# A change to a kernel

A Trainium2 kernel in raw Bass. Each change is traced through the code before it is run; then its result is given, and at the end why.

## The inputs

From the reference program:

~~~python
kernel_name = 'mk_xattn_seq_d1_seqx_r4_59fe81'
~~~

The reference program's inputs, by name, type and shape:

~~~text
x: float32 [2, 1024, 256]
ctx_1024: float32 [2, 77, 256]
L0_xattn_Wq_s: float32 [16, 256, 16]
L0_xattn_bq_s: float32 [16, 16]
L0_xattn_Wk_s: float32 [16, 256, 16]
L0_xattn_bk_s: float32 [16, 16]
L0_xattn_Wv_s: float32 [16, 256, 16]
L0_xattn_bv_s: float32 [16, 16]
L0_xattn_W1: float32 [256, 256]
L0_xattn_b1: float32 [256]
L0_xattn_g1: float32 [256]
L0_xattn_be1: float32 [256]
L0_xattn_Wq_c: float32 [16, 256, 16]
L0_xattn_bq_c: float32 [16, 16]
L0_xattn_Wk_c: float32 [16, 256, 16]
L0_xattn_bk_c: float32 [16, 16]
L0_xattn_Wv_c: float32 [16, 256, 16]
L0_xattn_bv_c: float32 [16, 16]
L0_xattn_W2: float32 [256, 256]
L0_xattn_b2: float32 [256]
L0_xattn_g2: float32 [256]
L0_xattn_be2: float32 [256]
L0_xattn_g3: float32 [256]
L0_xattn_be3: float32 [256]
L0_xattn_Wf1: float32 [256, 1024]
L0_xattn_bf1: float32 [1024]
L0_xattn_Wf2: float32 [1024, 256]
L0_xattn_bf2: float32 [256]
~~~

## The kernel

This version passes the check below. Parts that the changes do not touch are left out, as marked.

~~~python
from contextlib import ExitStack
import concourse.bass as bass
from concourse import mybir
ALU = mybir.AluOpType
ACT = mybir.ActivationFunctionType
AX = mybir.AxisListType
F32 = mybir.dt.float32
F32R = mybir.dt.float32r
BF16 = mybir.dt.bfloat16
P = 128
B, T, C, H, D = 2, 1024, 256, 16, 16
S_CTX = 77
FF = 4 * C
EPS = 1e-5
HI, LO = 0, 1
PASSES = [(HI, HI), (HI, LO), (LO, HI)]
KC = C // P
CHUNK = 512
CT = CHUNK // P
NCH = B * T // CHUNK
TILES = T // P
GH = 4
NG = B * H // GH
GW = GH * D
PARTS = 3
QP = [0, 0, 0, 1, 1, 2]
KP = [0, 1, 2, 0, 1, 0]
ROWS = D * len(QP)
ROWS_S = ROWS + PARTS
SCALE = float(D) ** 0.5
NEG = -1e30
BANK = 512
M_BANKS = 3
S_BANKS = 3
P_SLOTS = 3
BQ_S, BK_S, BQ_C, BK_C, G1, BE1, G2, BE2, G3, BE3, BF1 = 0, 2, 4, 6, 8, 10, 12, 14, 16, 18, 20
NCOLS = 20 + FF // P
BV_S, B1, BV_C, B2, BF2 = range(5)
W1, WQ_C, W2 = 0, C, 2 * C
COPY_AT = 1
class Attention:
    def __init__(self, causal, keys, buffers, lead, gap, rows):
        self.causal, self.keys, self.nb = causal, keys, buffers
        self.kt = -(-keys // P)
        self.kp = min(P, keys)
        self.steps = []
        for tiles in ([[0], [1], [2], [3], [4, 5], [6, 7]] if causal else [[0]]):
            off, pieces = 0, []
            for i in tiles:
                w = T - i * P if causal else T
                pieces.append((i, T - w, w, off))
                off += w
            self.steps.append((pieces, off))
        self.n_steps = len(self.steps)
        self.units = [(ui, h, k) for ui, (_, width) in enumerate(self.steps)
                      for h in range(GH) for k in range(-(-width // BANK))]
        self.chunks = []
        for t in range(TILES):
            keys_t = (t + 1) * P if causal else keys
            for s in range(0, keys_t, BANK):
                w = min(BANK, keys_t - s)
                nh = min(BANK // w, GH)
                self.chunks += [(t, h, nh, s, w) for h in range(0, GH, nh)]
        if causal:
            ends = [max(u for u, (ui, _, _) in enumerate(self.units) if ui == step) for step in (2, 3, 4, 5)]
            self.moves = dict(zip(("loaded", "inverted", "spread", "divided"), ((1, u) for u in ends)))
            self.moves["copied"] = (1, GH * 2 + COPY_AT)
        else:
            self.moves = {"copied": (2, 1), "loaded": (2, 4), "inverted": (2, 7), "spread": (3, 3), "divided": (3, 7)}
        self.order(lead, gap, rows)
    def order(self, lead, gap, rows):
        def spread(costs):
            total, at, out = sum(costs), 0.0, []
            for c in costs:
                out.append(at / total)
                at += c
            return out
        unit_at = spread([self.unit_width(u) + BANK for u in range(len(self.units))])
        chunk_at = spread([nh * w + 64 for _, _, nh, _, w in self.chunks])
        stream = [(g + chunk_at[c], ("chunk", g, c)) for g in range(NG) for c in range(len(self.chunks))]
        stream += [(g + 1 + gap, ("shift", g)) for g in range(NG)]
        for n, (first, second, normed) in enumerate(rows):
            stream += [(first + lead, ("rows", n, 0)), (second + lead, ("rows", n, 1)), (normed + lead, ("norm", n))]
        stream.sort(key=lambda e: e[0])
        self.pe, self.uses = [], []
        def use(what):
            if what[0] == "norm":
                self.pe.append(what)
                return
            self.pe.append(("m", len(self.uses)))
            self.uses.append(what)
        for g in range(NG):
            for u, (ui, h, k) in enumerate(self.units):
                while stream and stream[0][0] <= g + unit_at[u] + lead:
                    use(stream.pop(0)[1])
                self.pe.append(("score", g, u))
                if u + 1 == len(self.units) or self.units[u + 1][0] != ui:
                    if ui:
                        self.pe.append(("product", g, ui - 1))
                    elif g:
                        self.pe.append(("product", g - 1, self.n_steps - 1))
        for _, what in stream:
            use(what)
        self.pe.append(("product", NG - 1, self.n_steps - 1))
        self.use_at = {what: i for i, what in enumerate(self.uses)}
    def unit_width(self, u):
        ui, _, k = self.units[u]
        return min(BANK, self.steps[ui][1] - k * BANK)
    def unit_index(self, g, ui):
        return g * len(self.units) + sum(u[0] < ui for u in self.units)
    def behind(self, what, g, u):
        lag, unit = self.moves[what]
        return g - lag if g >= lag and u == unit else None
    def left(self, what):
        return range(NG - self.moves[what][0], NG)
    def step_end(self, g, u):
        ui = self.units[u][0]
        return ui if u + 1 == len(self.units) or self.units[u + 1][0] != ui else None
    def masks(self, g, ui):
        return self.kt * g + sum(len(pieces) for pieces, _ in self.steps[:ui + 1])
    def probs_slot(self, g, ui):
        return (self.n_steps * g + ui) % P_SLOTS
SELF = Attention(True, T, buffers=3, lead=1.35, gap=0.12, rows=[(6.8, 6.9, 7.15), (7.3, 7.4, 7.6)])
CROSS = Attention(False, S_CTX, buffers=5, lead=2.3, gap=0.5, rows=[(6.9, 7.0, 7.45), (7.5, 7.6, 7.99)])
SELF_EARLY = [14, 18, 22, 26, 30, 36, 44]
CROSS_EARLY = [12, 16]
def at_least(eng, sem, value):
    if not isinstance(value, int) or value > 0:
        eng.wait_ge(sem, value)
def build(nc, x, w_qkv, w_ctx, w_mid, w_f1, w_f2, ctx_t, cols, rows, out):
    x_d = x.rearrange("b t c -> (b t) c").rearrange("(n p) c -> p n c", p=P)
    out_d = out.rearrange("b t c -> (b t) c").rearrange("(n p) c -> p n c", p=P)
    q_dram = nc.dram_tensor("q_parts", (PARTS, NG, GW, T), BF16).ap()
    k_dram = nc.dram_tensor("k_parts", (PARTS, NG, GW, T), BF16).ap()
    qc_dram = nc.dram_tensor("qc_parts", (PARTS, NG, GW, T), BF16).ap()
    heads_dram = nc.dram_tensor("heads", (2, NG, GH, 2 * D, T), F32).ap()
    recip_dram = nc.dram_tensor("recip_rows", (2, NG // 2, 2 * GH, T), F32).ap()
    kc_dram = nc.dram_tensor("kc_parts", (PARTS, NG, GW, S_CTX), BF16).ap()
    with ExitStack() as ctx:
        def sb(name, shape, dt=F32):
            return ctx.enter_context(nc.sbuf_tensor(name, shape, dt))
        def sem(name):
            return ctx.enter_context(nc.semaphore(name))
# ... lines 144 to 153 left out
        recips = sb("recips", [P, T])
        sums = sb("sums", [P, 2 * GH * T // P])
        n_qkv, n_ctx = KC * 3 * C, KC * 2 * C
        wqkv = arena_h[:, 0:n_qkv].rearrange("p (k n) -> p k n", k=KC)
        wctx = arena_h[:, n_qkv:n_qkv + n_ctx].rearrange("p (k n) -> p k n", k=KC)
        ctxt = arena_h[:, n_qkv + n_ctx:n_qkv + n_ctx + KC * B * S_CTX].rearrange("p (k n) -> p k n", k=KC)
        with ExitStack() as self_only:
            arena_v = self_only.enter_context(nc.sbuf_tensor("arena_v", [P, NG * TILES * GW], F32))
# ... lines 162 to 168 left out
        wf1r = (wf1_high[:, :, :], wf1_low[:, :, :])
        v_group = sb("v_group", [P, 3, TILES, GH, 32])
        out_t = sb("out_t", [P, T])
        max_a = sb("max_a", [P, 2, GH, TILES])
        max_b = sb("max_b", [P, 2, GH, 4])
        neg_m = sb("neg_m", [P, GH * TILES])
        neg_r = sb("neg_r", [P, GH * TILES])
        shift = sb("shift", [P, PARTS, GH * TILES], BF16)
# ... lines 177 to 183 left out
        with ExitStack() as attention_only:
            stacks = attention_only.enter_context(nc.sbuf_tensor("stacks", [ROWS_S, 6, GH, T], BF16))
            arena_p = attention_only.enter_context(nc.sbuf_tensor("arena_p", [P, P_SLOTS * GH * T], F32))
# ... lines 187 to 195 left out
        def scratch(*shape):
            n = 1
            for s in shape:
                n *= s
            a = arena_p[:, at[0]:at[0] + n]
            at[0] += n
            names = "abcd"[:len(shape)]
            if len(shape) == 1:
                return a
            return a.rearrange("p (" + " ".join(names) + ") -> p " + " ".join(names),
                               **{k: s for k, s in zip(names, shape)})
# ... lines 207 to 209 left out
        ps = ctx.enter_context(nc.psum_tensor("ps", [P, 8, 512], F32))
        acc = ps[:, 6:8, :].rearrange("p b (j c) -> p (b j) c", c=C)
        out_region = ps[:, 6:8, :].rearrange("p b n -> p (b n)")
        def m_bank(use):
            return ps[:, S_BANKS + use % M_BANKS, :]
# ... lines 215 to 231 left out
            def __init__(self, pre, a):
                s = lambda name: sem(f"{pre}_{name}")
                self.q_in = [s(f"q_in{p}") for p in range(a.nb)]
                self.k_in = s("k_in")
                self.shift_in = [s(f"shift_in{p}") for p in range(a.nb)]
                self.v_set = s("v_set")
                self.max_full, self.max_read = s("max_full"), s("max_read")
                self.maxima = s("maxima")
                self.shift_step = s("shift_step")
                self.scores, self.exps = s("scores"), s("exps")
                self.masked = s("masked")
                self.pv = s("pv")
                self.out_copied = s("out_copied")
                self.heads_stored = s("heads_stored")
                self.heads_in = s("heads_in")
                self.recips_done = s("recips_done")
                self.recips_stored, self.recips_in = s("recips_stored"), s("recips_in")
                self.heads_done = s("heads_done")
        S1, S2 = Sems("self", SELF), Sems("cross", CROSS)
# ... lines 251 to 256 left out
        U_KC, U_QC, U_H = 4 * NCH, 4 * NCH + 2, 4 * NCH + 2 + 2 * NCH
# ... lines 258 to 273 left out
        def parts_landed(u):
            return 16 * sum(2 if U_KC <= v < U_QC else 1 for v in range(u % 4, u + 1, 4))
        def unit_bank(u):
            if u < U_KC:
                return (2, 6, 7, 2)[u % 4]
            return (2, 6)[u % 2] if u < U_H else 2 + u % 4
        block = ctx.enter_context(nc.Block())
        @block.sync
        def _(sp):
# ... lines 283 to 293 left out
            def store_parts(u):
                width, _, dsts = split_unit(u)
                sp.wait_ge(split_p, u + 1)
                for dst, c0, w in dsts:
                    sp.dma_start(dst, parts[:, u % 4, :, c0:c0 + w]).then_inc(parts_out[u % 4], 16)
            def load_blocks(src, dst, which, gs, arrived):
                for blk in range(len(QP)):
                    sp.dma_start(dst[blk * D:(blk + 1) * D],
                                 src[which[blk], gs, :, :].rearrange("g (h d) t -> d (g h) t", d=D))\
                        .then_inc(arrived, 16)
            def load_stacks(a, s, g):
                par = g % a.nb
                at_least(sp, s.scores, len(a.units) * (g - a.nb + 1))
                load_blocks(q_dram if a.causal else qc_dram, q_stack[:, par, :, :], QP, slice(g, g + 1), s.q_in[par])
                if a.causal:
                    load_blocks(k_dram, k_self[:, par, :, :], KP, slice(g, g + 1), s.q_in[par])
            def attention(a, s, lo, hi=None):
                def load_shift(g):
                    sp.wait_ge(s.max_read, a.use_at["shift", g] + 1)
                    for k in range(PARTS):
                        n = GH * TILES
                        dst = q_stack[ROWS + k:ROWS + k + 1, g % a.nb, :, :]
                        sp.dma_start(dst.rearrange("o h (i t) -> o (h i) t", t=P), shift_t[k * n:(k + 1) * n, :])\
                            .then_inc(s.shift_in[g % a.nb], 16)
                def load_heads(g):
                    if g % 2 == 0:
                        return
                    sp.wait_ge(s.heads_stored, 16 * (g + 1))
                    at_least(sp, s.heads_done, g // 2)
                    src = heads_dram[0 if a.causal else 1, g - 1:g + 1].rearrange("g h r t -> (g h) r t")
                    sp.dma_start(sums[:, :], src[:, D, :].rearrange("h (s c) -> h s c", c=sums.shape[1]))\
                        .then_inc(s.heads_in, 16)
                    sp.dma_start(heads_out[:, g // 2, :], src[:, 0:D, :]).then_inc(s.heads_in, 16)
                def store_recips(g):
                    if g % 2 == 0:
                        return
                    sp.wait_ge(s.recips_done, g // 2 + 1)
                    dst = recip_dram[0 if a.causal else 1, g // 2]
                    sp.dma_start(dst.rearrange("h (s c) -> (h s) c", c=sums.shape[1]), sums[:, :])\
                        .then_inc(s.recips_stored, 16)
                def spread_recips(g):
                    if g % 2 == 0:
                        return
                    dst = recip_dram[0 if a.causal else 1, g // 2]
                    sp.wait_ge(s.recips_stored, 16 * (g // 2 + 1))
                    at_least(sp, s.heads_done, g // 2)
                    sp.dma_start(recips[:, :], dst.rearrange("h (o t) -> h o t", o=1).to_broadcast([2 * GH, D, T]))\
                        .then_inc(s.recips_in, 16)
                for op, *what in a.pe[lo:hi]:
                    if op == "m" and a.uses[what[0]][0] == "shift":
                        load_shift(a.uses[what[0]][1])
                    if op == "score" and a.behind("loaded", *what) is not None:
                        load_heads(a.behind("loaded", *what))
                    if op == "score" and a.behind("inverted", *what) is not None:
                        store_recips(a.behind("inverted", *what))
                    if op == "score" and a.behind("spread", *what) is not None:
                        spread_recips(a.behind("spread", *what))
                    if a.causal and op == "score" and what[0] == NG - 1 and a.step_end(*what) == 1:
                        sp.wait_ge(S1.v_set, NG)
                        sp.dma_start(wf1, w_f1.rearrange("(k p) n -> p k n", p=P)).then_inc(ff_in, 16)
                        sp.dma_start(wf2, w_f2.rearrange("(k p) n -> p k n", p=P)).then_inc(ff_in, 16)
                    if op == "score" and what[1] + 1 == len(a.units):
                        if what[0] + a.nb < NG:
                            load_stacks(a, s, what[0] + a.nb)
                        if a.causal and what[0] == NG - 3:
                            sp.wait_ge(S1.scores, len(a.units) * (NG - 2))
                            load_blocks(kc_dram, k_ctx.rearrange("p g h t -> p (g h) t"), KP, slice(0, NG), S2.k_in)
                if hi is None:
                    for g in range(NG):
                        if g in a.left("loaded"):
                            load_heads(g)
                        if g in a.left("inverted"):
                            store_recips(g)
                        if g in a.left("spread"):
                            spread_recips(g)
            def wait_parts(units):
                for slot in range(4):
                    sp.wait_ge(parts_out[slot], parts_landed(max(u for u in range(units) if u % 4 == slot)))
            for u in range(U_QC):
                if u == 2 * NCH:
                    wait_parts(2 * NCH)
                    load_stacks(SELF, S1, 0)
                if u == 3 * NCH:
                    load_stacks(SELF, S1, 1)
                store_parts(u)
            load_stacks(SELF, S1, 2)
            wait_parts(U_QC)
            attention(SELF, S1, 0)
            for n in range(NCH):
                if n == NCH - 1:
                    attention(CROSS, S2, 0, CROSS_EARLY[-1])
                store_parts(U_QC + 2 * n)
                store_parts(U_QC + 2 * n + 1)
                if n == 1:
                    wait_parts(U_QC + NCH)
                if n >= 1 and n < NCH - 1:
                    load_stacks(CROSS, S2, 2 * n - 2)
                    load_stacks(CROSS, S2, 2 * n - 1)
            wait_parts(U_H)
            load_stacks(CROSS, S2, 4)
            attention(CROSS, S2, CROSS_EARLY[-1])
            for n in range(NCH):
                for half in range(2):
# ... lines 397 to 401 left out
        def _(pool):
            c = [0]
            def made(ins, n=1):
                ins.then_inc(consts, 1)
                c[0] += 1
# ... lines 407 to 416 left out
            def ln_root(k):
                pool.wait_ge(ln_var, k + 1)
                pool.tensor_scalar(veps[:, k % 2, :], mean_var[:, k % 2, :, 1], EPS, None, ALU.add)\
                    .then_inc(ln_veps, 1)
                pool.wait_ge(ln_veps, k + 1)
                pool.tensor_tensor(rstd[:, k % 2, :], veps[:, k % 2, :], neghalf[:, :], ALU.pow)\
                    .then_inc(ln_rstd, 1)
            def add_bias(k):
                n = k % NCH
                r = (B1, B2, BF2)[k // NCH]
                pool.wait_ge(ln_done, CT * (k + 1))
                if k == 0:
                    pool.wait_ge(row_in, 16)
                for j in range(CT):
                    xt = xs[:, n * CT + j, :]
                    ins = pool.tensor_tensor(xt, xt, row[:, r, :], ALU.add)
                ins.then_inc(bias_added, 1)
            def third_parts(*units):
                for u in units:
                    width, _, _ = split_unit(u)
                    p = parts[:, u % 4, :, 0:width]
                    pool.wait_ge(split_v, 2 * u + 2)
                    pool.tensor_tensor(p[:, 2, :], rest[:, u % 2, 0:width], p[:, 1, :], ALU.subtract)\
                        .then_inc(split_p, 1)
            def weight_halves(high, low, w, done):
                pool.tensor_copy(high, w).then_inc(done, 1)
                pool.wait_ge(done, 1)
                pool.tensor_tensor(low, w, high, ALU.subtract).then_inc(done, 1)
            def attention(a, s, lo=0, hi=None):
                def set_v(g):
                    pool.wait_ge(acc_read, 2 * a_at["v", 1 + 2 * (g // (NG // B))] + 2 if a.causal
                                 else 2 * a_at["vc", 0] + 2)
                    if a.causal:
                        at_least(pool, s.pv, a.n_steps * (g - 2))
                        src = v_self[:, g, :, :].rearrange("p i (h d) -> p i h d", d=D)
                        dst = v_group[:, g % 3, :, :, 0:D]
                    else:
                        src = v_ctx[:, :, :].rearrange("p g (h d) -> p g h d", d=D)
                        dst = v_group[0:S_CTX, 0, :, :, 0:D]
                    pool.tensor_copy(dst, src).then_inc(s.v_set, 1)
                def split_shift(g):
                    pool.wait_ge(s.maxima, g + 1)
                    m = max_a[:, g % 2, :, :].rearrange("p h i -> p (h i)")
                    base = 5 * g
                    pool.tensor_scalar(neg_m[:, :], m, -1.0, None, ALU.mult).then_inc(s.shift_step, 1)
                    pool.wait_ge(s.shift_step, base + 1)
                    pool.tensor_copy(shift[:, 0, :], neg_m[:, :]).then_inc(s.shift_step, 1)
                    pool.wait_ge(s.shift_step, base + 2)
                    pool.tensor_tensor(neg_r[:, :], neg_m[:, :], shift[:, 0, :], ALU.subtract)\
                        .then_inc(s.shift_step, 1)
                    pool.wait_ge(s.shift_step, base + 3)
                    pool.tensor_copy(shift[:, 1, :], neg_r[:, :]).then_inc(s.shift_step, 1)
                    pool.wait_ge(s.shift_step, base + 4)
                    pool.tensor_tensor(shift[:, 2, :], neg_r[:, :], shift[:, 1, :], ALU.subtract)\
                        .then_inc(s.shift_step, 1)
                def mask(g, ui):
                    pool.wait_ge(s.exps, a.unit_index(g, ui + 1))
                    for i, q0, w, off in a.steps[ui][0]:
                        blk = probs[:, a.probs_slot(g, ui), :, off:off + P]
                        pool.affine_select(out=blk, in_=blk, compare_op=ALU.is_ge, fill=0.0, base=0,
                                           pattern=[[0, GH], [1, P]], channel_multiplier=-1).then_inc(s.masked, 1)
                if lo == 0:
                    set_v(0)
                for op, *what in a.pe[lo:hi]:
                    if op == "m" and a.uses[what[0]] == ("chunk", a.uses[what[0]][1], len(a.chunks) - 1):
                        g = a.uses[what[0]][1]
                        split_shift(g)
                        if not a.causal and g in (NG - 5, NG - 4):
                            add_bias(NCH + 2 + g - (NG - 5))
                        if not a.causal and g == NG - 1:
                            pool.wait_ge(ff_in, 32)
                            weight_halves(*wf1r, wf1, wf1_halves)
                    if op == "norm":
                        ln_root((NCH if a.causal else 2 * NCH) + what[0])
                    if op == "score" and a.causal and a.step_end(*what) is not None:
                        mask(what[0], a.step_end(*what))
                        if a.step_end(*what) == 0 and what[0] + 1 < NG:
                            set_v(what[0] + 1)
# ... lines 495 to 518 left out
            attention(CROSS, S2, CROSS_EARLY[1])
            pool.wait_ge(S2.pv, CROSS.n_steps * NG)
            weight_halves(wf2r[:, HI], wf2r[:, LO], wf2, wf2_halves)
            add_bias(2 * NCH)
# ... lines 523 to 527 left out
        def _(act):
            def copy_norm(k):
                i, p = k, k % 2
                gcol, bcol = ((G1, BE1), (G2, BE2), (G3, BE3))[k // NCH]
                for kc in range(KC):
                    act.wait_ge(tp_full, 2 * i + kc + 1)
                    if kc == 0 and 2 <= k < NCH:
                        act.wait_ge(acc_full, 2 * a_at["v", k - 2] + 2)
                    if kc == 0 and NCH + 2 <= k < 2 * NCH:
                        act.wait_ge(ring_full, U_QC + 2 * (k - NCH - 2) + 2)
                    if kc == 0 and 2 * NCH + 2 <= k:
                        act.wait_ge(ring_full, U_H + 8 * (k - 2 * NCH - 2) + 8)
                        act.wait_ge(xn_low, KC * (k - 2 * NCH - 1))
                    if k >= 2 * NCH:
                        nc.scalar.activation(xn_r[:, HI, p, kc, :], ps[:, kc, :], ACT.Identity,
                                             scale=col[:, gcol + kc:gcol + kc + 1],
                                             bias=col[:, bcol + kc:bcol + kc + 1]).then_inc(xn_full, 1)
                    nc.scalar.activation(xn_t[:, p, kc, :], ps[:, kc, :], ACT.Identity,
                                         scale=col[:, gcol + kc:gcol + kc + 1],
                                         bias=col[:, bcol + kc:bcol + kc + 1]).then_inc(tp_read, 1)
            def split(u):
                width, c, _ = split_unit(u)
                src = ps[:, unit_bank(u), 0:width]
                act.wait_ge(ring_full, u + 1)
                at_least(act, split_v, 2 * (u - 2) + 1)
                nc.scalar.activation(full[:, u % 2, 0:width], src, ACT.Identity, bias=col[:, c:c + 1])\
                    .then_inc(split_a, 1)
                if u >= 4:
                    act.wait_ge(parts_out[u % 4], parts_landed(u - 4))
                nc.scalar.activation(parts[:, u % 4, 0, 0:width], src, ACT.Identity, bias=col[:, c:c + 1])\
                    .then_inc(split_a, 1)
            def attention(a, s):
                def exp(g, u):
                    ui, h, k = a.units[u]
                    unit, width = len(a.units) * g + u, a.unit_width(u)
                    if u == 0 or a.units[u - 1][0] != ui:
                        at_least(act, s.pv, a.n_steps * g + ui - P_SLOTS + 1)
                    act.wait_ge(s.scores, unit + 1)
                    nc.scalar.activation(probs[0:a.kp, a.probs_slot(g, ui), h, k * BANK:k * BANK + width],
                                         ps[0:a.kp, unit % S_BANKS, 0:width], ACT.Exp, scale=SCALE)\
                        .then_inc(s.exps, 1)
                def copy_out(g):
                    act.wait_ge(s.pv, a.n_steps * (g + 1))
                    at_least(act, s.heads_stored, 16 * g)
                    nc.scalar.activation(out_t[:, :], out_region, ACT.Copy).then_inc(s.out_copied, 1)
                def store_out(g):
                    act.wait_ge(s.out_copied, g + 1)
                    act.dma_start(heads_dram[0 if a.causal else 1, g].rearrange("h r t -> (h r) t"), out_t[:, :])\
                        .then_inc(s.heads_stored, 16)
                copied = None
                for op, *what in a.pe:
                    if op == "score":
                        exp(*what)
                        if copied is not None:
                            store_out(copied)
                            copied = None
                    if op == "score" and a.behind("copied", *what) is not None:
                        copied = a.behind("copied", *what)
                        copy_out(copied)
                for g in a.left("copied"):
                    copy_out(g)
                    store_out(g)
            act.wait_ge(col_in, 16)
            for k in range(NCH):
                copy_norm(k)
                if k:
                    for u in range(4):
                        split(4 * (k - 1) + u)
            for u in range(4):
                split(4 * (NCH - 1) + u)
            for u in range(2):
                split(U_KC + u)
            act.wait_ge(split_p, U_QC)
            act.wait_ge(acc_full, 2 * a_at["vc", 0] + 2)
            act.wait_ge(tp_full, 2 * NCH)
            attention(SELF, S1)
            copy_norm(NCH)
            copy_norm(NCH + 1)
            for n in range(NCH):
                if n >= 2:
                    copy_norm(NCH + n)
                for u in range(2):
                    split(U_QC + 2 * n + u)
            act.wait_ge(split_p, U_H)
            act.wait_ge(ring_full, U_H)
            attention(CROSS, S2)
            def hidden(n):
                if n:
                    act.wait_ge(acc_full, 2 * a_at["f", n - 1] + 2)
                for f in range(FF // P):
                    u = U_H + n * (FF // P) + f
                    act.wait_ge(ring_full, u + 1)
                    nc.scalar.activation(hid_r[:, HI, f, :], ps[:, 2 + u % 4, :], ACT.Relu,
                                         bias=col[:, BF1 + f:BF1 + f + 1]).then_inc(hid_full, 1)
                    at_least(act, hid_low, u - U_H - 1)
                    nc.scalar.activation(full[:, u % 2, :], ps[:, 2 + u % 4, :], ACT.Relu,
                                         bias=col[:, BF1 + f:BF1 + f + 1]).then_inc(hid_done, 1)
            for n in range(NCH):
                copy_norm(2 * NCH + n)
                hidden(n)
        @block.tensor
        def _(pe):
            def turn_norm(k):
                i, p = k, k % 2
                pe.wait_ge(ln_done, CT * (k + 1))
                for kc in range(KC):
                    at_least(pe, tp_read, 2 * (i - 1) + kc + 1)
                    for j in range(CT):
                        ins = nc.tensor.transpose(ps[:, kc, j * P:(j + 1) * P], xn[:, p, j, kc * P:(kc + 1) * P],
                                                  identf[:, :])
                    ins.then_inc(tp_full, 1)
            def ring_free(u):
                if u < U_KC:
                    n, c = divmod(u, 4)
                    if c in (1, 2) and n:
                        pe.wait_ge(acc_read, 2 * a_at["v", n - 1] + c)
                    elif c == 3 or c == 0 and n:
                        pe.wait_ge(split_a, 2 * (u - 3 if c else u - 1) + 2)
                elif u < U_QC:
                    if u == U_KC:
                        pe.wait_ge(split_a, 2 * U_KC)
                    else:
                        pe.wait_ge(acc_read, 2 * a_at["v", NCH - 1] + 1)
                elif u < U_H:
                    n, hh = divmod(u - U_QC, 2)
                    if hh and n >= 2:
                        pe.wait_ge(acc_read, 2 * a_at["w", 2 * NCH - 1] + 1)
                    if n:
# ... lines 656 to 658 left out
            def project(u, k, weights, rhs, width):
                ring_free(u)
                for kc in range(KC):
                    ins = nc.tensor.matmul(ps[:, unit_bank(u), 0:width], weights(kc), rhs(kc),
                                           start=(kc == 0), stop=(kc == KC - 1))
                ins.then_inc(ring_full, 1)
            def rows_product(key, lhs_t, rhs, n_k):
                i = a_at[key]
                for half in range(2):
                    at_least(pe, acc_read, 2 * (i - 1) + half + 1)
                    if key[0] == "v":
                        pe.wait_ge(split_a, 2 * (4 * key[1] + 1 + half) + 2)
                    if half == 0 and key == ("w", NCH + 2):
                        pe.wait_ge(split_a, 2 * (U_QC + 3) + 2)
                    for j in (2 * half, 2 * half + 1):
# ... lines 674 to 677 left out
            def qkv(n):
                p = n % 2
                if n == 0:
                    pe.wait_ge(wqkv_in, 16)
                pe.wait_ge(tp_read, 2 * n + 2)
                for s in range(4):
                    project(4 * n + s, n, lambda kc: wqkv[:, kc, s * P:(s + 1) * P],
                            lambda kc: xn_t[:, p, kc, :], CHUNK)
                    if n == NCH - 1:
                        attention(SELF, S1, SELF_EARLY[s], SELF_EARLY[s + 1])
                rows_product(("v", n), lambda k, j: xn_t[:, p, k, j * P:(j + 1) * P],
                             lambda k: wqkv[:, k, 2 * C:3 * C], KC)
            def context():
# ... lines 691 to 697 left out
                for b in range(B):
# ... lines 699 to 701 left out
                    ins.then_inc(acc_full, 1)
            def attention(a, s, lo, hi=None):
                def k_rows(n, g, h, lo, hi):
                    return (k_self[0:n, g % a.nb, h, lo:hi] if a.causal else k_ctx[0:n, g, h, lo:hi])
# ... lines 706 to 721 left out
                def shift_rows(use, g):
                    pe.wait_ge(s.shift_step, 5 * (g + 1))
                    dst = m_bank(use).bitcast(BF16)[0:PARTS * GH * TILES, 0:P]
                    return nc.tensor.transpose(dst, shift[:, :, :].rearrange("p a b -> p (a b)"), identb[:, :])
                def rows(use, n, half):
                    pe.wait_ge(s.heads_done, KC)
                    if a.causal and n == 0:
                        pe.wait_ge(mid_in, 16)
                    w0 = W1 if a.causal else W2
                    for j in range(2):
                        t0 = n * CHUNK + (2 * half + j) * P
                        for kc in range(KC):
                            ins = nc.tensor.matmul(m_bank(use)[:, j * C:(j + 1) * C], heads_out[:, kc, t0:t0 + P],
                                                   wmid[:, kc, w0:w0 + C], start=(kc == 0), stop=(kc == KC - 1))
                    return ins
                def score(g, u):
                    ui, h, k = a.units[u]
                    unit = len(a.units) * g + u
# ... lines 740 to 751 left out
                def product(g, ui):
# ... lines 753 to 756 left out
                    if ui == 0:
                        pe.wait_ge(s.v_set, g + 1 if a.causal else 1)
                        at_least(pe, s.out_copied, g)
                    slot = a.probs_slot(g, ui)
                    for i, q0, w, off in a.steps[ui][0]:
                        for bank in range(2):
# ... lines 763 to 766 left out
                            for h in range(GH):
                                v = v_group[0:a.kp, g % 3, i, h, :] if a.causal else v_group[0:a.kp, 0, g, h, :]
                                o = off + lo - q0
                                ins = nc.tensor.matmul(out_region[32 * h:32 * h + 32, lo:hi], v,
                                                       probs[0:a.kp, slot, h, o:o + hi - lo],
                                                       start=(i == 0), stop=last, skip_group_check=True)
                    ins.then_inc(s.pv, 1)
                for op, *what in a.pe[lo:hi]:
                    if op == "score":
                        score(*what)
                    elif op == "product":
                        product(*what)
# ... lines 779 to 785 left out
            for k in range(NCH):
                turn_norm(k)
                if k:
                    qkv(k - 1)
            attention(SELF, S1, 0, SELF_EARLY[0])
            qkv(NCH - 1)
            attention(SELF, S1, SELF_EARLY[4], SELF_EARLY[5])
            context()
            attention(SELF, S1, SELF_EARLY[5], SELF_EARLY[6])
            pe.wait_ge(split_a, 2 * U_QC)
            pe.wait_ge(acc_read, 2 * a_at["vc", 0] + 2)
            pe.wait_ge(consts, 9)
            attention(SELF, S1, SELF_EARLY[6])
            pe.wait_ge(S1.max_read, len(SELF.uses))
            pe.wait_ge(S1.exps, NG * len(SELF.units))
            def heads_product(k, s, w0):
                b, t0 = k % NCH // 2, k % 2 * CHUNK
                pe.wait_ge(s.heads_done, KC * (b + 1))
                rows_product(("w", k), lambda kc, j: heads_out[:, KC * b + kc, t0 + j * P:t0 + (j + 1) * P],
                             lambda kc: wmid[:, kc, w0:w0 + C], KC)
            def qc(n):
                k = NCH + n
                pe.wait_ge(tp_read, 2 * k + 2)
                for hh in range(2):
                    project(U_QC + 2 * n + hh, k, lambda kc: wmid[:, kc, WQ_C + hh * P:WQ_C + (hh + 1) * P],
                            lambda kc: xn_t[:, k % 2, kc, :], CHUNK)
            turn_norm(NCH)
            turn_norm(NCH + 1)
            pe.wait_ge(S1.out_copied, NG)
            qc(0)
            qc(1)
            heads_product(NCH + 2, S1, W1)
            heads_product(NCH + 3, S1, W1)
            turn_norm(NCH + 2)
            qc(2)
            attention(CROSS, S2, 0, CROSS_EARLY[0])
            turn_norm(NCH + 3)
            attention(CROSS, S2, CROSS_EARLY[0], CROSS_EARLY[1])
            qc(3)
            pe.wait_ge(split_a, 2 * U_H)
            attention(CROSS, S2, CROSS_EARLY[1])
            pe.wait_ge(S2.exps, NG * len(CROSS.units))
            pe.wait_ge(S2.max_read, len(CROSS.uses))
            pe.wait_ge(wf1_halves, 2)
            def feed_out(n):
                pe.wait_ge(hid_low, (FF // P) * (n + 1))
                if n == 0:
                    pe.wait_ge(wf2_halves, 2)
                    pe.wait_ge(S2.out_copied, NG)
                terms = [(k, hw, hx) for k in range(FF // P) for hx, hw in PASSES]
                rows_product(("f", n), lambda t, j: hid_r[:, terms[t][2], terms[t][0], j * P:(j + 1) * P],
                             lambda t: wf2r[:, terms[t][1], terms[t][0], :], len(terms))
            def hidden(n):
                k = 2 * NCH + n
                pe.wait_ge(xn_low, KC * (n + 1))
                for f in range(FF // P):
                    u = U_H + n * (FF // P) + f
                    ring_free(u)
                    terms = [(kc, hw, hx) for kc in range(KC) for hw, hx in PASSES]
                    for i, (kc, hw, hx) in enumerate(terms):
                        ins = nc.tensor.matmul(ps[:, 2 + u % 4, :], wf1r[hw][:, kc, f * P:(f + 1) * P],
                                               xn_r[:, hx, k % 2, kc, :], start=(i == 0),
                                               stop=(i == len(terms) - 1))
                    ins.then_inc(ring_full, 1)
            turn_norm(2 * NCH)
            for n in range(NCH):
                hidden(n)
                if n + 1 < NCH:
                    turn_norm(2 * NCH + n + 1)
                feed_out(n)
                if n + 2 < NCH:
                    heads_product(2 * NCH + n + 2, S2, W2)
        @block.vector
        def _(dve):
            def ln_sums(k):
                n, p = k % NCH, k % 2
                at_least(dve, ln_var, k)
                at_least(dve, ln_done, CT * (k - 1))
                for j in range(CT):
                    nc.vector.bn_stats(stats[:, j, :], xs[:, n * CT + j, :]).then_inc(ln_stats, 1)
                dve.wait_ge(ln_stats, CT * (k + 1))
                for j in range(CT):
                    ins = nc.vector.bn_aggr(mean_var[:, p, j, :], stats[:, j, :])
                ins.then_inc(ln_var, 1)
            def ln_apply(k):
                n, p = k % NCH, k % 2
                dve.wait_ge(ln_rstd, k + 1)
                if 2 <= k < NCH or NCH + 2 <= k < 2 * NCH or 2 * NCH + 2 <= k:
                    dve.wait_ge(tp_full, 2 * (k - 2) + 2)
                for j in range(CT):
                    nc.vector.tensor_scalar(xn[:, p, j, :], xs[:, n * CT + j, :], mean_var[:, p, j, 0:1],
                                            rstd[:, p, j:j + 1], ALU.subtract, ALU.mult).then_inc(ln_done, 1)
            def split(u):
                width, _, _ = split_unit(u)
                p, f = parts[:, u % 4, :, 0:width], full[:, u % 2, 0:width]
                r = rest[:, u % 2, 0:width]
                dve.wait_ge(split_a, 2 * u + 2)
                at_least(dve, split_p, u - 1)
                nc.vector.tensor_tensor(r, f, p[:, 0, :], ALU.subtract).then_inc(split_v, 1)
                dve.wait_ge(split_v, 2 * u + 1)
                nc.vector.tensor_copy(p[:, 1, :], r).then_inc(split_v, 1)
            def add_v(n):
                b, i0 = n // 2, (n % 2) * CT
                for half in range(2):
                    dve.wait_ge(acc_full, 2 * a_at["v", n] + half + 1)
                    for j in (2 * half, 2 * half + 1):
                        dst = v_self[:, 4 * b:4 * b + 4, i0 + j, :]
                        ins = nc.vector.tensor_tensor(dst, acc[:, j, :].rearrange("p (g c) -> p g c", g=4),
                                                      row[:, BV_S, :].rearrange("p (g c) -> p g c", g=4), ALU.add)
                    ins.then_inc(acc_read, 1)
            def add_half(bank, n, half):
                xt = xs[:, n * CT + 2 * half:n * CT + 2 * half + 2, :]
                return nc.vector.tensor_tensor(xt, bank, xt, ALU.add)
            def add_rows(key, n, bias_k):
                i = a_at[key]
                dve.wait_ge(bias_added, bias_k + 1)
                for half in range(2):
                    dve.wait_ge(acc_full, 2 * i + half + 1)
                    add_half(acc[:, 2 * half:2 * half + 2, :], n, half).then_inc(acc_read, 1)
                dve.wait_ge(acc_read, 2 * i + 2)
            def attention(a, s, lo, hi=None):
                def chunk(use, g, c):
                    t, h0, nh, s0, w = a.chunks[c]
                    p = g % 2
                    if c == 0:
                        at_least(dve, s.shift_step, 5 * (g - 2) + 1)
                        at_least(dve, s.maxima, g - 1)
                    dst = max_b[:, p, h0:h0 + nh, t - 4:t - 3] if s0 else max_a[:, p, h0:h0 + nh, t:t + 1]
                    nc.vector.tensor_reduce(dst, m_bank(use)[:, 0:nh * w].rearrange("p (h w) -> p h w", h=nh),
                                            AX.X, ALU.max).then_inc(s.max_read, 1)
                    if c + 1 == len(a.chunks):
                        dve.wait_ge(s.max_read, use + 1)
                        late = max_a[:, p, :, 4:8]
                        nc.vector.tensor_tensor(late, late, max_b[:, p, :, :] if a.causal else late, ALU.max)\
                            .then_inc(s.maxima, 1)
                def shift_rows(use, g):
                    if g:
                        dve.wait_ge(s.shift_in[(g - 1) % a.nb], 16 * PARTS * ((g - 1) // a.nb + 1))
                    src = m_bank(use).bitcast(BF16)[0:PARTS * GH * TILES, 0:P]
                    nc.vector.tensor_copy(shift_t[:, :], src).then_inc(s.max_read, 1)
                def rows(use, n, half):
                    norm = (NCH if a.causal else 2 * NCH) + n
                    dve.wait_ge(bias_added, norm - NCH + 1)
                    add_half(m_bank(use).rearrange("p (j c) -> p j c", c=C), n, half).then_inc(s.max_read, 1)
                    if half:
                        dve.wait_ge(s.max_read, use + 1)
                        ln_sums(norm)
                def invert_sums(g):
                    if g % 2 == 0:
                        return
                    dve.wait_ge(s.heads_in, 32 * (g // 2 + 1))
                    nc.vector.reciprocal(sums[:, :], sums[:, :]).then_inc(s.recips_done, 1)
                def divide_heads(g):
                    if g % 2 == 0:
                        return
                    dve.wait_ge(s.recips_in, 16 * (g // 2 + 1))
                    o = heads_out[:, g // 2, :]
                    nc.vector.tensor_tensor(o, o, recips[:, :], ALU.mult).then_inc(s.heads_done, 1)
                for op, *what in a.pe[lo:hi]:
                    if op == "score" and a.behind("inverted", *what) is not None:
                        invert_sums(a.behind("inverted", *what))
                    if op == "score" and a.behind("divided", *what) is not None:
                        divide_heads(a.behind("divided", *what))
                    if op == "norm":
                        ln_apply((NCH if a.causal else 2 * NCH) + what[0])
                    if op != "m":
                        continue
                    use = what[0]
                    kind, *of = a.uses[use]
                    dve.wait_ge(s.max_full, use + 1)
                    {"chunk": chunk, "shift": shift_rows, "rows": rows}[kind](use, *of)
                return invert_sums, divide_heads
            for n in range(3):
                dve.wait_ge(x_in[n], 16)
                ln_sums(n)
                ln_apply(n)
            dve.wait_ge(row_in, 16)
            for n in range(3):
                for u in range(4):
                    split(4 * n + u)
                add_v(n)
                if n == 0:
                    dve.wait_ge(x_in[3], 16)
                    ln_sums(3)
                    ln_apply(3)
            attention(SELF, S1, 0, SELF_EARLY[0])
            for u in range(4):
                attention(SELF, S1, SELF_EARLY[u], SELF_EARLY[u + 1])
                split(4 * (NCH - 1) + u)
            add_v(NCH - 1)
            attention(SELF, S1, SELF_EARLY[4], SELF_EARLY[5])
            for u in range(2):
                split(U_KC + u)
            for b in range(B):
                dve.wait_ge(acc_full, 2 * a_at["vc", 0] + b + 1)
                nc.vector.tensor_tensor(v_ctx[:, 4 * b:4 * b + 4, :],
                                        acc[0:S_CTX, 2 * b, :].rearrange("p (g c) -> p g c", g=4),
                                        row[0:S_CTX, BV_C, :].rearrange("p (g c) -> p g c", g=4), ALU.add)\
                    .then_inc(acc_read, 1)
            invert_sums, divide_heads = attention(SELF, S1, SELF_EARLY[5])
            dve.wait_ge(S1.pv, SELF.n_steps * NG)
            split(U_QC)
            invert_sums(NG - 1)
            for u in range(1, 4):
                split(U_QC + u)
            divide_heads(NG - 1)
            for n in range(2, NCH):
                add_rows(("w", NCH + n), n, n)
                ln_sums(NCH + n)
                ln_apply(NCH + n)
            for u in range(4, 6):
                split(U_QC + u)
            attention(CROSS, S2, 0, CROSS_EARLY[1])
            for u in range(6, 8):
                split(U_QC + u)
            invert_sums, divide_heads = attention(CROSS, S2, CROSS_EARLY[1])
            dve.wait_ge(S2.pv, CROSS.n_steps * NG)
            def xn_low_half(n):
                k = 2 * NCH + n
                for kc in range(KC):
                    dve.wait_ge(tp_read, 2 * k + kc + 1)
                    nc.vector.tensor_tensor(xn_r[:, LO, k % 2, kc, :], xn_t[:, k % 2, kc, :],
                                            xn_r[:, HI, k % 2, kc, :], ALU.subtract).then_inc(xn_low, 1)
            def hidden_low_halves(n, fs):
                for f in fs:
                    u = n * (FF // P) + f
                    dve.wait_ge(hid_done, u + 1)
                    nc.vector.tensor_tensor(hid_r[:, LO, f, :], full[:, (U_H + u) % 2, :], hid_r[:, HI, f, :],
                                            ALU.subtract).then_inc(hid_low, 1)
            xn_low_half(0)
            for n in range(NCH):
                if n == 0:
                    hidden_low_halves(n, range(0, 1))
                    divide_heads(NG - 3)
                    hidden_low_halves(n, range(1, 4))
# ... lines 1021 to 1023 left out
                elif n + 1 < NCH:
# ... lines 1025 to 1028 left out
                    hidden_low_halves(n, range(4, FF // P))
                else:
                    hidden_low_halves(n, range(FF // P))
                if n + 1 < NCH:
                    xn_low_half(n + 1)
                add_rows(("f", n), n, 2 * NCH + n)
def kernel(x, ctx_1024, **w):
# ... lines 1036 to 1039 left out
    def flat(name):
        return w[name].transpose(1, 0, 2).reshape(C, H * D)
    def channel_cols(v):
        return v.reshape(-1, P).T
# ... lines 1044 to 1057 left out
    args = [nc.dram_tensor(f"in_{k}", v.shape, mybir.dt.from_np(v.dtype), kind="ExternalInput").ap()
            for k, v in arrays.items()]
    out = nc.dram_tensor("out", (B, T, C), F32, kind="ExternalOutput").ap()
# ... lines 1061 to 1064 left out
~~~

## The check

Each version is built for the chip and then run in the instruction-level simulator with its race detector on. The run must end, and the outputs must be finite and agree with the reference within bounds. A version can fail by a data race, a semaphore race, a deadlock, NaN or inf, wrong values, a read of memory that it has not written, or a refusal by the build. The simulator fills memory that was never written with NaN and refuses most reads of bytes that still belong to an earlier tile.

## Change 1, to the kernel above

~~~diff
--- before.py
+++ after.py
@@ -37,7 +37,6 @@
 NCOLS = 20 + FF // P
 BV_S, B1, BV_C, B2, BF2 = range(5)
 W1, WQ_C, W2 = 0, C, 2 * C
-COPY_AT = 1
 class Attention:
     def __init__(self, causal, keys, buffers, lead, gap, rows):
         self.causal, self.keys, self.nb = causal, keys, buffers
@@ -62,11 +61,10 @@
                 nh = min(BANK // w, GH)
                 self.chunks += [(t, h, nh, s, w) for h in range(0, GH, nh)]
         if causal:
-            ends = [max(u for u, (ui, _, _) in enumerate(self.units) if ui == step) for step in (2, 3, 4, 5)]
-            self.moves = dict(zip(("loaded", "inverted", "spread", "divided"), ((1, u) for u in ends)))
-            self.moves["copied"] = (1, GH * 2 + COPY_AT)
+            ends = [max(u for u, (ui, _, _) in enumerate(self.units) if ui == step) for step in (2, 3, 5)]
+            self.moves = dict(zip(("loaded", "inverted", "divided"), ((1, u) for u in ends)))
         else:
-            self.moves = {"copied": (2, 1), "loaded": (2, 4), "inverted": (2, 7), "spread": (3, 3), "divided": (3, 7)}
+            self.moves = {"loaded": (2, 4), "inverted": (2, 7), "divided": (3, 6)}
         self.order(lead, gap, rows)
     def order(self, lead, gap, rows):
         def spread(costs):
@@ -119,7 +117,7 @@
     def masks(self, g, ui):
         return self.kt * g + sum(len(pieces) for pieces, _ in self.steps[:ui + 1])
     def probs_slot(self, g, ui):
-        return (self.n_steps * g + ui) % P_SLOTS
+        return (self.n_steps * g + ui + (not self.causal)) % P_SLOTS
 SELF = Attention(True, T, buffers=3, lead=1.35, gap=0.12, rows=[(6.8, 6.9, 7.15), (7.3, 7.4, 7.6)])
 CROSS = Attention(False, S_CTX, buffers=5, lead=2.3, gap=0.5, rows=[(6.9, 7.0, 7.45), (7.5, 7.6, 7.99)])
 SELF_EARLY = [14, 18, 22, 26, 30, 36, 44]
@@ -324,17 +322,13 @@
                     sp.dma_start(sums[:, :], src[:, D, :].rearrange("h (s c) -> h s c", c=sums.shape[1]))\
                         .then_inc(s.heads_in, 16)
                     sp.dma_start(heads_out[:, g // 2, :], src[:, 0:D, :]).then_inc(s.heads_in, 16)
-                def store_recips(g):
+                def spread_recips(g):
                     if g % 2 == 0:
                         return
                     sp.wait_ge(s.recips_done, g // 2 + 1)
                     dst = recip_dram[0 if a.causal else 1, g // 2]
                     sp.dma_start(dst.rearrange("h (s c) -> (h s) c", c=sums.shape[1]), sums[:, :])\
                         .then_inc(s.recips_stored, 16)
-                def spread_recips(g):
-                    if g % 2 == 0:
-                        return
-                    dst = recip_dram[0 if a.causal else 1, g // 2]
                     sp.wait_ge(s.recips_stored, 16 * (g // 2 + 1))
                     at_least(sp, s.heads_done, g // 2)
                     sp.dma_start(recips[:, :], dst.rearrange("h (o t) -> h o t", o=1).to_broadcast([2 * GH, D, T]))\
@@ -345,9 +339,7 @@
                     if op == "score" and a.behind("loaded", *what) is not None:
                         load_heads(a.behind("loaded", *what))
                     if op == "score" and a.behind("inverted", *what) is not None:
-                        store_recips(a.behind("inverted", *what))
-                    if op == "score" and a.behind("spread", *what) is not None:
-                        spread_recips(a.behind("spread", *what))
+                        spread_recips(a.behind("inverted", *what))
                     if a.causal and op == "score" and what[0] == NG - 1 and a.step_end(*what) == 1:
                         sp.wait_ge(S1.v_set, NG)
                         sp.dma_start(wf1, w_f1.rearrange("(k p) n -> p k n", p=P)).then_inc(ff_in, 16)
@@ -363,8 +355,6 @@
                         if g in a.left("loaded"):
                             load_heads(g)
                         if g in a.left("inverted"):
-                            store_recips(g)
-                        if g in a.left("spread"):
                             spread_recips(g)
             def wait_parts(units):
                 for slot in range(4):
@@ -581,12 +571,15 @@
                         if copied is not None:
                             store_out(copied)
                             copied = None
-                    if op == "score" and a.behind("copied", *what) is not None:
-                        copied = a.behind("copied", *what)
+                    if op == "score" and a.step_end(*what) == 0 and what[0]:
+                        copied = what[0] - 1
                         copy_out(copied)
-                for g in a.left("copied"):
-                    copy_out(g)
-                    store_out(g)
+                if copied is not None:
+                    store_out(copied)
+                if not a.causal:
+                    copy_norm(2 * NCH)
+                copy_out(NG - 1)
+                store_out(NG - 1)
             act.wait_ge(col_in, 16)
             for k in range(NCH):
                 copy_norm(k)
@@ -623,7 +616,8 @@
                     nc.scalar.activation(full[:, u % 2, :], ps[:, 2 + u % 4, :], ACT.Relu,
                                          bias=col[:, BF1 + f:BF1 + f + 1]).then_inc(hid_done, 1)
             for n in range(NCH):
-                copy_norm(2 * NCH + n)
+                if n:
+                    copy_norm(2 * NCH + n)
                 hidden(n)
         @block.tensor
         def _(pe):
@@ -823,8 +817,10 @@
             attention(CROSS, S2, CROSS_EARLY[0], CROSS_EARLY[1])
             qc(3)
             pe.wait_ge(split_a, 2 * U_H)
-            attention(CROSS, S2, CROSS_EARLY[1])
+            attention(CROSS, S2, CROSS_EARLY[1], -1)
             pe.wait_ge(S2.exps, NG * len(CROSS.units))
+            turn_norm(2 * NCH)
+            attention(CROSS, S2, -1)
             pe.wait_ge(S2.max_read, len(CROSS.uses))
             pe.wait_ge(wf1_halves, 2)
             def feed_out(n):
@@ -847,7 +843,6 @@
                                                xn_r[:, hx, k % 2, kc, :], start=(i == 0),
                                                stop=(i == len(terms) - 1))
                     ins.then_inc(ring_full, 1)
-            turn_norm(2 * NCH)
             for n in range(NCH):
                 hidden(n)
                 if n + 1 < NCH:
@@ -999,7 +994,6 @@
             for u in range(6, 8):
                 split(U_QC + u)
             invert_sums, divide_heads = attention(CROSS, S2, CROSS_EARLY[1])
-            dve.wait_ge(S2.pv, CROSS.n_steps * NG)
             def xn_low_half(n):
                 k = 2 * NCH + n
                 for kc in range(KC):
~~~

### Trace

1. Hunks in order.
- `COPY_AT` and the "copied" and "spread" moves go. Causal "divided" stays at the end of step 5. Cross "divided" moves from (3,7) to (3,6).
- `probs_slot` adds 1 for cross, which touches slots of `arena_p`.
- SP: `store_recips` is folded into `spread_recips`, which now runs at "inverted" (`sums`, `recips`, `recips_stored`, `recips_in`).
- ACT: `copy_out(g-1)` runs at the end of step 0 of group g. The tail becomes `store_out(copied)`, then `copy_norm(2 * NCH)` for cross, then `copy_out(7)` and `store_out(7)`. The later loop skips n = 0.
- PE: `turn_norm(2 * NCH)` moves ahead of the last cross product (banks 0 and 1, `tp_full`).
- DVE: the wait on `S2.pv` before `xn_low_half(0)` is removed.

2. Do the deleted names have readers left? In printed code, `left("copied")`, `behind("copied")` and both "spread" uses are all removed. The zip has three names and three ends, for steps 2, 3 and 5.

3. Causal `copy_out`. Step 0 has width 1024, so two units for each of 4 heads: u = 0..7. `step_end` gives 0 at u = 7. The order list places `("product", g - 1, 5)` directly after score (g,7). At g = 1, ACT finishes exp(1,7) and waits for `pv` >= 6. That product follows score(1,7), and its group-0 exps were issued earlier on ACT. Product(1,0) comes after step 1 and waits for `out_copied` >= 1, which is that copy. Middle group g = 4: the copy of 3 waits for 24 and product(4,0) waits for 4. Last group g = 7: the copy of 6 waits for 42, and the tail copy waits for 48. No cycle appears. While ACT waits, PE can run ahead over three score banks, and the needed product is already behind score (g,7).

4. Cross `copy_out`. One step, u = 0..7. After exp(g,7), ACT waits for `pv` >= g. PE issues product(g-1) after score(g,7), and its `out_copied` wait of g-1 was met by the copy made in the previous group. exp(g,0) asks for `pv` >= g-2, already met. At g = 7, `copied` = 6 and no further exp follows, so the new tail `store_out(copied)` supplies `heads_stored` = 112. `copy_out(7)` waits for exactly 16*7 = 112.

5. Does `out_t` get overwritten before its DMA ends? `copy_out(g)` waits for 16*g, every earlier store's full count, and `store_out` waits for `out_copied`. The changed order keeps both waits.

6. SP merge. `spread_recips(g)` waits for `recips_done`, stores `sums`, waits for `recips_stored`, then for `heads_done` >= g//2, then fills `recips`. In SELF, g = 3 runs at (4, end of step 3). DVE inverts at the same entry, needing `heads_in` 64 from the load at the end of step 2. `heads_done` >= 1 comes from divide(1) at (2, end of step 5). In CROSS, spread(3) is at (5,7) and needs divide(1), at (4,6), whose `recips_in` comes from SP at (3,7). divide(3) at (6,6) follows SP's (5,7). No wait looks forward. The two DMAs through `recip_dram` remain separated by the completion count, as the Trainium skill requires for a DMA that reads an earlier one's output.

7. Tail of the recips. Cross g = 5: load at (7,4) needs `heads_stored` 96, given by `store_out(5)` after exp(7,0). Its spread is at (7,7). `divide_heads(NG - 3)` runs later on DVE. The remaining g = 7: `load_heads(7)` waits for `heads_done` >= 3, given by that divide, and then spread(7). The DVE inversion of 7 is presumably in lines 1021 to 1023, left out. SELF's g = 7 stays: store, spread, with the DVE invert and divide printed in that order.

8. PE slice. Is `pe[-1]` the final product? `order` appends `("product", NG - 1, n_steps - 1)` after draining the stream, so yes. `[16:-1]` holds every leftover "m" and "norm", and `[-1:]` only product(7,0).

9. Can `turn_norm(8)` block forever? It waits for `ln_done` >= 36. DVE's `ln_apply(8)` is reached in its unsplit list, fed by Pool's `ln_root(8)`, which is before Pool's own `pv` wait. Cross rows need `heads_done` 2, met by divide(3) at (6,6). None needs product(7). ACT's `copy_norm(8)` then waits for `tp_full` 17 and 18, which PE issues before product(7). Product(7) needs `out_copied` 7, set at ACT's (7,7). ACT then copies group 7 on `pv` = 8. The chain closes without a loop.

10. PSUM. `turn_norm(8)` writes banks 0 and 1, which are score banks. `pe.wait_ge(S2.exps, 64)` precedes it, so all exp reads ended. Its `tp_read` waits, 15 and 16, are old values. M uses are in banks 3 to 5, and product(7) is in 6 and 7 while ACT reads 0 and 1: disjoint banks. `hidden(0)` follows the `S2.exps` and `max_read` waits, so banks 2 to 5 are free.

11. `copy_norm(8)` writes `xn_t` parity 0, last read by qc(2). ACT had already waited for `ring_full` >= U_H. It runs once, since the loop has `if n:`, so `tp_read` counts still agree.

12. Does `xn_r` overlap probabilities that product(7) reads? `xn_r` needs 2*2*2*512 = 4096 words by its indices, one slot of 4*1024. Its placement is in lines left out. New cross slots: g = 5 -> 0, g = 6 -> 1, g = 7 -> 2. ACT has waited for `pv` >= 7 in `copy_out(6)` before `copy_norm(8)`, so slots 0 and 1 are dead. Only slot 2 is live. If `xn_r` sits in slot 0, slot 1 or the stacks (all scores done), it is safe. If it sits in slot 2, the write races with product(7). The printed lines do not decide; the slot shift changes the live slot from 1 to 2.

13. Slot change at the phase seam. Cross g = 0 writes slot 1 with no `pv` wait. ACT already waited for SELF's `pv` 48, so every self reader is finished. `product` and `exp` both use `probs_slot`.

14. Removed DVE wait. `xn_low_half(0)` waits for `tp_read` 17 and 18, raised by ACT after its `xn_r` HI and `xn_t` writes, and after `pv` >= 7. `hidden_low_halves` waits for `hid_done`, raised on ACT after `copy_out(7)`, hence after `pv` = 8. So `hid_r` may lie over slot 2. Pool keeps its own `pv` wait for `wf2r`.

15. Weighing. Semaphore counts, order and banks close on printed lines. The riskiest new access is the early `xn_r` write beside product(7). `copy_out(6)`'s `pv` wait closes it for two slots, and the third depends on an unseen placement. Nothing printed shows a failure, so the forecast is a pass with that reserve.

Verdict before the run: it passes the check (chance of passing: 82 in 100).

### Result

The version passed the check.

## Why change 1 passed

A near version deadlocked:

~~~text
DeadlockException: Deadlock detected!
simulate(): machine quiescent with 65 timeline(s) still parked — deadlock:
  core 0 I-2050: parked on SemWait { wait: SyncWait { sync_type: semaphore, id: 181, ant_name: Some("cross_heads_stored"), wait_mode: sem_ge_imm, wait_value: Some(112), wait_reg: None }, receive_overhead_ns: 8 }
  core 0 I-418: parked on SemWait { wait: SyncWait { sync_type: semaphore, id: 181, ant_name: Some("cross_heads_stored"), wait_mode: sem_ge_imm, wait_value: Some(128), wait_reg: None }, receive_overhead_ns: 0 }
[cut]
~~~

From that version to this one (the hunks that bear on the fault; 10 others are left out):

~~~diff
--- before.py
+++ after.py
@@ -63,9 +62,8 @@
                 self.chunks += [(t, h, nh, s, w) for h in range(0, GH, nh)]
         if causal:
-            ends = [max(u for u, (ui, _, _) in enumerate(self.units) if ui == step) for step in (2, 3, 3, 5)]
-            self.moves = dict(zip(("loaded", "inverted", "spread", "divided"), ((1, u) for u in ends)))
-            self.moves["copied"] = (1, GH * 2 + COPY_AT)
+            ends = [max(u for u, (ui, _, _) in enumerate(self.units) if ui == step) for step in (2, 3, 5)]
+            self.moves = dict(zip(("loaded", "inverted", "divided"), ((1, u) for u in ends)))
         else:
-            self.moves = {"copied": (1, 7), "loaded": (2, 4), "inverted": (2, 7), "spread": (3, 2), "divided": (3, 6)}
+            self.moves = {"loaded": (2, 4), "inverted": (2, 7), "divided": (3, 6)}
         self.order(lead, gap, rows)
     def order(self, lead, gap, rows):
@@ -582,10 +572,13 @@
                             store_out(copied)
                             copied = None
-                    if op == "score" and a.behind("copied", *what) is not None:
-                        copied = a.behind("copied", *what)
+                    if op == "score" and a.step_end(*what) == 0 and what[0]:
+                        copied = what[0] - 1
                         copy_out(copied)
-                for g in a.left("copied"):
-                    copy_out(g)
-                    store_out(g)
+                if copied is not None:
+                    store_out(copied)
+                if not a.causal:
+                    copy_norm(2 * NCH)
+                copy_out(NG - 1)
+                store_out(NG - 1)
             act.wait_ge(col_in, 16)
             for k in range(NCH):
~~~

The easiest place to break is the end of ACT's CROSS loop. A head group's store is deferred: `store_out(copied)` runs only after the next `exp`. The new trigger, `a.step_end(*what) == 0 and what[0]`, fires for CROSS at u = 7. At g = 7 that sets `copied` = 6 after the last `exp`, so the loop never issues the store. The line after the loop, `if copied is not None:` with `store_out(copied)`, issues it. Then `copy_out(NG - 1)` can meet its wait, `at_least(act, s.heads_stored, 16 * g)` = 112.

The near version had `"copied": (1, 7)`, the same position, but its tail ran only over `a.left("copied")`, which is group 7 alone. Seven stores are needed for 112 and only six were issued, giving 96. I-2050 is parked on `cross_heads_stored` at 112, which matches `copy_out(7)`. I-418, parked at 128, is likely SP's `load_heads(7)`, whose wait is `16 * (g + 1)`.

SELF was safe in both. Its copy falls at unit 9 in the near version and unit 7 here, with later exps in the same group. The deciding rule comes from the code's counts, and the message confirms it.

The early `copy_norm(2 * NCH)` is kept from the scores by PE's wait on `S2.exps`, and from probability slots 0 and 1 by the `pv` >= 7 wait in `copy_out(6)`.

On a chip. No chip run of this version is shown, and a pass in the simulator leaves that open.

The trace in hindsight. The forecast was right. Step 4 decided it: no `exp` follows the copy of group 6, so the tail store supplies 112 before `copy_out(7)`. That is exactly the wait the near version could not meet.

Step 12 rested on left-out lines for where `xn_r` lies. The pass shows that the simulator's race detector found no conflict with product(7), without revealing the address. Step 7 presumed that the inversion for group 7 stands in left-out lines; the run ended with right values, which supports it. The new schedule without the slot shift is not run as a variant of its own.

To carry over. When a deferred action is issued only by the next loop trip and its trigger moves to the last unit, check that the tail flushes the pending one before any wait that counts it.
